# A change to a kernel

A Trainium2 kernel in Tile for eight cores. Each change is traced through the code before it is run; then its result is given, and at the end why.

## The inputs

From the reference program:

~~~python
kernel_name = 'mk_decoder_preln_d1_seqx_r8_c6dde1'
~~~

The reference program's inputs, by name, type and shape, before any split over the cores:

~~~text
x: bfloat16 [32, 64, 256]
ctx_1024: bfloat16 [32, 64, 128]
fside_BxSx2_0: bfloat16 [32, 64, 2]
L0_attn_Wq: bfloat16 [256, 2048]
L0_attn_bq: bfloat16 [2048]
L0_attn_Wk: bfloat16 [256, 128]
L0_attn_bk: bfloat16 [128]
L0_attn_Wv: bfloat16 [256, 128]
L0_attn_bv: bfloat16 [128]
L0_attn_Wo: bfloat16 [2048, 256]
L0_attn_bo: bfloat16 [256]
L0_xattn_Wq: bfloat16 [256, 256]
L0_xattn_Wkv: bfloat16 [128, 512]
L0_xattn_Wout: bfloat16 [256, 256]
L0_xattn_bout: bfloat16 [256]
L0_ffn_gate_w: bfloat16 [16, 256]
L0_ffn_expert_up_w: bfloat16 [16, 352, 256]
L0_ffn_expert_down_w: bfloat16 [16, 256, 176]
L0_ffn_shared_up_w: bfloat16 [704, 256]
L0_ffn_shared_down_w: bfloat16 [256, 352]
~~~

## The kernel

This version passes the check below.

~~~python
import math
import ml_dtypes
import numpy as np
import concourse.bass as bass
from concourse import mybir
BF = mybir.dt.bfloat16
F32 = mybir.dt.float32
ACT = mybir.ActivationFunctionType
ALU = mybir.AluOpType
AX = mybir.AxisListType
ALL = ("core_a", "core_b", "hbm")
GROUP = [list(range(8))]
MAGIC = 12582912.0
def input_shard_spec():
    return {
        "x": (ALL, None, None),
        "ctx_1024": (ALL, None, None),
        "fside_BxSx2_0": (ALL, None, None),
        "L0_ffn_expert_up_w": (ALL, None, None),
        "L0_ffn_expert_down_w": (ALL, None, None),
    }
def _consts():
    ident = np.eye(128, dtype=np.float32)
    neg = np.zeros((4, 32, 2, 2, 2, 64), np.float32)
    for g in range(4):
        for hf in range(2):
            for j in range(2):
                for i in range(2):
                    neg[g, hf * 16 + g * 4 + 2 * j + i, hf, j, i, :] = -1.0
    neg = neg.reshape(128, 512)
    sel = np.zeros((32, 4, 384), np.float32)
    for i in range(4):
        src = [2 * i] * 176 + [2 * i + 1] * 176 + [8] * 32
        for j, e in enumerate(src):
            sel[e, i, j] = 1.0
    sel = sel.reshape(32, 1536)
    bf = np.concatenate([ident, neg], axis=1).astype(ml_dtypes.bfloat16)
    sel = sel.astype(ml_dtypes.bfloat16)
    f = np.zeros((128, 36), np.float32)
    for p in range(128):
        f[p, (p % 32) // 8] = 1.0
    k = 4
    for fn in range(2):
        for ax in range(2):
            for half in range(2):
                for pr in range(2):
                    sgn = -1.0 if (fn == 0 and pr == 0) else 1.0
                    f[:, k] = sgn * (10000.0 ** (-half / 2.0)) / (2 * math.pi)
                    f[:, k + 16] = 0.25 if fn == 1 else 0.0
                    k += 1
    return bf, f, sel
def kernel(tc, ins, outs):
    nc = tc.nc
    out = outs[0]
    cb, cf, cs_ = _consts()
    cb_d = nc.inline_tensor(cb, name="k_const_bf")
    cs_d = nc.inline_tensor(cs_, name="k_const_sel")
    cf_d = nc.inline_tensor(cf, name="k_const_f32")
    MS = {mybir.EngineType.PE, mybir.EngineType.DVE, mybir.EngineType.Activation, mybir.EngineType.Pool}
    with (
        tc.sbuf_pool(name="sb", bufs=1) as sb,
        tc.sbuf_pool(name="wk", bufs=4) as wk,
        tc.psum_pool(name="psa", bufs=2) as psa,
        tc.psum_pool(name="psb", bufs=2) as psb,
        tc.psum_pool(name="psf", bufs=3) as psf,
        tc.psum_pool(name="psc", bufs=1) as psc,
        tc.manual_schedule(engines=MS),
    ):
        nps = [0]
        P = "ab"
        I32 = mybir.dt.int32
        isq8 = 1.0 / math.sqrt(8.0)
        def bank(pool, dtype=F32):
            nps[0] += 1
            p = {"a": psa, "b": psb, "f": psf}[pool]
            return p.tile([128, 512 if dtype == F32 else 1024], dtype, tag=pool, name=f"{pool}{nps[0]}")
        def S(shape, dtype, name):
            return sb.tile(shape, dtype, name=name)
        xt = S([128, 2, 256], BF, "xt")
        pos = S([128, 2, 2], BF, "pos")
        cfs = S([128, 36], F32, "cfs")
        cst = S([128, 640], BF, "cst")
        sel = S([128, 4, 384], BF, "sel")
        zt = S([128, 256], BF, "zt")
        nc.vector.memset(zt[:], 0.0)
        wkv = S([128, 2, 256], BF, "wkv")
        bcol = S([128, 2], BF, "bcol")
        bvbc = S([64, 128], BF, "bvbc")
        bobc = S([128, 256], BF, "bobc")
        boutbc = S([128, 256], BF, "boutbc")
        ctxn = S([128, 2, 128], BF, "ctxn")
        wkv2 = S([128, 512], BF, "wkv2")
        unat = S([88, 8, 256], BF, "unat")
        dnat = S([128, 2, 384], BF, "dnat")
        snat = S([32, 2, 256], BF, "snat")
        cnat = S([96, 2, 256], BF, "cnat")
        cdnat = S([128, 2, 96], BF, "cdnat")
        wo = S([128, 16, 256], BF, "wo")
        wq2 = S([128, 2, 256], BF, "wq2")
        wout = S([128, 2, 256], BF, "wout")
        gnat = S([16, 256], BF, "gnat")
        def rowbc(name, n):
            return ins[name][:].rearrange("(o n) -> o n", o=1).to_broadcast([n, ins[name].shape[0]])
        xin = ins["x"][:].flatten_outer_dims().rearrange("(t p) h -> p t h", p=128)
        shu = ins["L0_ffn_shared_up_w"][:].rearrange("(g r) h -> r g h", g=2)
        shd = ins["L0_ffn_shared_down_w"][:].rearrange("(a p) i -> p a i", p=128)
        woin = ins["L0_attn_Wo"][:].rearrange("(h p) n -> p h n", p=128)
        nc.sync.dma_start(out=xt[:], in_=xin)
        nc.scalar.dma_start(out=pos[:], in_=ins["fside_BxSx2_0"][:].flatten_outer_dims().rearrange("(t p) c -> p t c", p=128))
        nc.sync.dma_start(out=cst[:, 0:128], in_=cb_d[:, 0:128])
        nc.scalar.dma_start(out=cfs[:], in_=cf_d[:])
        nc.sync.dma_start(out=wkv[:, :, 128:256], in_=ins["L0_attn_Wv"][:].rearrange("(c p) d -> p c d", p=128))
        nc.scalar.dma_start(out=wkv[:, :, 0:128], in_=ins["L0_attn_Wk"][:].rearrange("(c p) d -> p c d", p=128))
        nc.gpsimd.dma_start(out=bcol[:, 0:1], in_=ins["L0_attn_bk"][:].rearrange("(p o) -> p o", o=1))
        nc.gpsimd.dma_start(out=bcol[:, 1:2], in_=ins["L0_attn_bv"][:].rearrange("(p o) -> p o", o=1))
        for k in range(4):
            nc.sync.dma_start(out=wo[:, k * 4 : (k + 1) * 4, :], in_=woin[:, k * 4 : (k + 1) * 4, :])
            if k == 1:
                nc.sync.dma_start(out=bvbc[:], in_=rowbc("L0_attn_bv", 64))
        nc.sync.dma_start(out=bobc[:], in_=rowbc("L0_attn_bo", 128))
        nc.sync.dma_start(out=ctxn[:], in_=ins["ctx_1024"][:].flatten_outer_dims().rearrange("(t p) c -> p t c", p=128))
        nc.sync.dma_start(out=unat[:], in_=ins["L0_ffn_expert_up_w"][:].rearrange("e (q p) h -> p (e q) h", p=88))
        pid = nc.sync.partition_id()
        nc.sync.dma_start(out=snat[:], in_=shu[bass.ds(pid * 32, 32), :, :])
        nc.sync.dma_start(out=wkv2[:], in_=ins["L0_xattn_Wkv"][:])
        nc.sync.dma_start(out=dnat[:, :, 352:384], in_=shd[:, :, bass.ds(pid * 32, 32)])
        for a in range(2):
            nc.sync.dma_start(
                out=dnat[:, a, 0:352].rearrange("p (e i) -> p e i", e=2),
                in_=ins["L0_ffn_expert_down_w"][:, a * 128 : (a + 1) * 128, :].rearrange("e p i -> p e i"),
            )
        nc.sync.dma_start(out=wq2[:], in_=ins["L0_xattn_Wq"][:].rearrange("(c p) n -> p c n", p=128))
        nc.sync.dma_start(out=cst[:, 128:640], in_=cb_d[:, 128:640])
        nc.sync.dma_start(out=wout[:], in_=ins["L0_xattn_Wout"][:].rearrange("(c p) n -> p c n", p=128))
        nc.sync.dma_start(out=boutbc[:], in_=rowbc("L0_xattn_bout", 128))
        nc.sync.dma_start(out=gnat[:], in_=ins["L0_ffn_gate_w"][:])
        nc.sync.dma_start(out=sel[0:32], in_=cs_d[:].rearrange("p (r n) -> p r n", r=4))
        ident = cst[:, 0:128]
        neg = cst[:, 128:640].rearrange("p (f j n) -> p f j n", f=2, j=2)
        vbd = [S([128, 2, 16, 18], BF, f"vbd{t}") for t in range(2)]
        cwTs = [S([128, 2, 128], BF, f"cwT{t}") for t in range(2)]
        grp = [S([128, 8], F32, f"grp{t}") for t in range(2)]
        cw = [S([128, 2, 32], BF, f"cw{t}") for t in range(2)]
        xb = S([128, 2, 256], F32, "xb")
        lnc = S([128, 2], F32, "lnc")
        nc.gpsimd.memset(lnc[:, 0:1], 1e-5)
        nc.gpsimd.memset(lnc[:, 1:2], -0.5)
        def pool_prep():
            for t in range(2):
                nc.gpsimd.memset(vbd[t][:], 0.0)
                nc.gpsimd.memset(vbd[t][0:64, :, :, 8:9], 1.0)
                nc.gpsimd.memset(vbd[t][64:128, :, :, 17:18], 1.0)
                nc.gpsimd.memset(grp[t][:], -1.0)
                nc.gpsimd.memset(cw[t][:], 0.0)
                nc.gpsimd.memset(cw[t][:, :, 8:9], 1.0)
                if t == 0:
                    nc.gpsimd.dma_start(out=cnat[:], in_=shu[256:352, :, :])
                    nc.gpsimd.dma_start(out=cdnat[:], in_=shd[:, :, 256:352])
                    nc.gpsimd.tensor_add(xb[:], xt[:], bobc[:].unsqueeze(1).to_broadcast([128, 2, 256]))
        def pool_prep2():
            for lo, hi in ((32, 64), (64, 128)):
                nc.gpsimd.memset(sel[lo:hi], 0.0)
                for t in range(2):
                    nc.gpsimd.memset(cwTs[t][lo:hi], 0.0)
        raw = S([128, 2, 16], F32, "raw")
        trn = S([128, 2, 16], F32, "trn")
        tab = S([128, 2, 2, 16, 8], BF, "tab")
        warm = S([1, 1], F32, "warm")
        bcf = S([128, 2], F32, "bcf")
        def rope_table():
            nc.vector.tensor_mul(
                raw[:].rearrange("p t (f a b) -> p t f a b", f=2, a=2),
                pos[:].unsqueeze(2).unsqueeze(4).to_broadcast([128, 2, 2, 2, 4]),
                cfs[:, 4:20].rearrange("p (f a b) -> p f a b", f=2, a=2).unsqueeze(1).to_broadcast([128, 2, 2, 2, 4]),
            )
            yield
            nc.vector.tensor_add(raw[:], raw[:], cfs[:, 20:36].unsqueeze(1).to_broadcast([128, 2, 16]))
            yield
            nc.vector.tensor_scalar(trn[:], raw[:], MAGIC, MAGIC, ALU.add, ALU.subtract)
            yield
            nc.vector.tensor_sub(raw[:], raw[:], trn[:])
            nc.scalar.activation(
                tab[:].rearrange("p t f h c -> p (t f) h c"),
                raw[:].rearrange("p t (f c) -> p (t f) c", f=2).unsqueeze(2).to_broadcast([128, 4, 16, 8]),
                ACT.Sin, scale=6.2831850,
            )
            nc.scalar.activation(warm[:], tab[0:1, 0, 0, 0, 0:1], ACT.Exp)
            yield
        def layernorm(x_ap, name, xn, pool=False):
            st = S([128, 6], F32, name + "_st")
            mv = S([128, 2], F32, name + "_mv")
            rs = S([128, 1], F32, name + "_rs")
            nc.vector.bn_stats(st[:], x_ap)
            yield
            nc.vector.bn_aggr(mv[:], st[:])
            yield
            if pool:
                ve = S([128, 1], F32, name + "_v")
                nc.gpsimd.tensor_add(ve[:], mv[:, 1:2], lnc[:, 0:1])
                nc.gpsimd.tensor_tensor(rs[:], ve[:], lnc[:, 1:2], ALU.pow)
                yield
            else:
                vv = S([128, 1], F32, name + "_v")
                y0 = S([128, 1], F32, name + "_y")
                hh = S([128, 1], F32, name + "_h")
                qq = S([128, 1], F32, name + "_q")
                nc.vector.tensor_scalar(vv[:], mv[:, 1:2], 1e-5, 64.0 / 9.0, ALU.add, ALU.mult)
                yield
                nc.vector.tensor_scalar(y0[:].bitcast(I32), vv[:].bitcast(I32), -0.5, 1597463007.0, ALU.mult, ALU.add)
                yield
                nc.vector.scalar_tensor_tensor(hh[:], y0[:], vv[:], y0[:], ALU.mult, ALU.mult)
                yield
                nc.vector.scalar_tensor_tensor(qq[:], hh[:], 10.0 / 3.0, hh[:], ALU.subtract, ALU.mult)
                yield
                nc.vector.scalar_tensor_tensor(rs[:], qq[:], 5.0, y0[:], ALU.add, ALU.mult)
                yield
            nc.vector.tensor_scalar(xn[:], x_ap, mv[:, 0:1], rs[:], ALU.subtract, ALU.mult)
            yield
        def to_T(xn, dst, pool, act=False):
            pb = bank(pool, BF)
            for c in range(2):
                nc.tensor.transpose(pb[:, c * 128 : (c + 1) * 128], xn[:, c * 128 : (c + 1) * 128], ident)
            yield
            (nc.scalar.copy if act else nc.vector.tensor_copy)(dst[:], pb[:, 0:256].rearrange("p (c n) -> p c n", c=2))
            yield
        def rope(pa, pbk, t, dst, name):
            t1 = S([128, 2, 128], BF, name + "_t1")
            t2 = S([128, 2, 128], BF, name + "_t2")
            nc.vector.tensor_mul(t1[:], pa, csT[:, t, 1, :].unsqueeze(1).to_broadcast([128, 2, 128]))
            yield
            nc.vector.tensor_mul(t2[:], pbk, csT[:, t, 0, :].unsqueeze(1).to_broadcast([128, 2, 128]))
            yield
            nc.vector.tensor_add(dst, t1[:], t2[:])
            yield
        wo2 = S([128, 8, 256], BF, "wo2")
        wos = S([128, 256], BF, "wos")
        pw = [None]
        def wo_add(k):
            nc.vector.tensor_add(wo2[:, 2 * k : 2 * k + 2, :], wo[:, 4 * k : 4 * k + 2, :], wo[:, 4 * k + 2 : 4 * k + 4, :])
        def wo_mm(k):
            if k == 0:
                pw[0] = bank("f")
            for h in range(2 * k, 2 * k + 2):
                nc.tensor.matmul(pw[0][:, 0:256], ident, wo2[:, h, :], start=(h == 0), stop=(h == 7))
            if k == 3:
                nc.scalar.copy(wos[:], pw[0][:, 0:256])
        wloc = S([128, 3, 768], BF, "wloc")
        wall = [S([128, 8, 768], BF, f"wall{j}") for j in range(3)]
        def weight_prep():
            for hf in range(2):
                pb = bank("f", BF)
                for e in range(2):
                    for q in range(4):
                        gu, k = q // 2, q % 2
                        o = gu * 384 + e * 176 + k * 88
                        nc.tensor.transpose(pb[:, o : o + 88], unat[:, e * 4 + q, hf * 128 : (hf + 1) * 128], ident[0:88, 0:88])
                for gu in range(2):
                    o = gu * 384 + 352
                    nc.tensor.transpose(pb[:, o : o + 32], snat[:, gu, hf * 128 : (hf + 1) * 128], ident[0:32, 0:32])
                nc.scalar.copy(
                    wloc[:, :, hf * 256 : (hf + 1) * 256].rearrange("p j (g n) -> p g j n", g=2),
                    pb[:, 0:768].rearrange("p (g j n) -> p g j n", g=2, j=3),
                )
                yield
            pb = bank("f", BF)
            for t in range(3):
                for a in range(2):
                    o = t * 256 + a * 128
                    nc.tensor.transpose(pb[:, o : o + 128], dnat[:, a, t * 128 : (t + 1) * 128], ident)
            nc.scalar.copy(wloc[:, :, 512:768], pb[:, 0:768].rearrange("p (j n) -> p j n", j=3))
            yield
            for j in range(3):
                with tc.collective(replica_groups=GROUP, shared_outs=[wall[j][:]], sems=1) as cc:
                    (recv,) = cc.sems
                    inc = cc.remote_dma_broadcast_einops(wall[j][:], wloc[:, j, :], remote_sem=recv, repeat="R p f -> S p R f")
                    cc.wait_inc(recv, inc, acquire=[wall[j][:]])
            yield
        cup = S([128, 384], BF, "cup")
        cdn = S([96, 256], BF, "cdn")
        gateT = S([128, 2, 16], BF, "gateT")
        def common_prep():
            pb = bank("f", BF)
            for hf in range(2):
                for gu in range(2):
                    o = (hf * 2 + gu) * 96
                    nc.tensor.transpose(pb[:, o : o + 96], cnat[:, gu, hf * 128 : (hf + 1) * 128], ident[0:96, 0:96])
            nc.scalar.copy(cup[:], pb[:, 0:384])
            pb = bank("f", BF)
            for a in range(2):
                nc.tensor.transpose(pb[0:96, a * 128 : (a + 1) * 128], cdnat[:, a, :], ident)
            nc.scalar.copy(cdn[:], pb[0:96, 0:256])
            pb = bank("f", BF)
            for c in range(2):
                nc.tensor.transpose(pb[:, c * 16 : (c + 1) * 16], gnat[:, c * 128 : (c + 1) * 128], ident[0:16, 0:16])
            nc.scalar.copy(gateT[:], pb[:, 0:32].rearrange("p (c n) -> p c n", c=2))
        def swapped(w, dst):
            wv = w.rearrange("p c (n two) -> p c n two", two=2)
            dv = dst.rearrange("p c (n two) -> p c n two", two=2)
            for i in range(2):
                nc.gpsimd.tensor_copy(dv[:, :, :, i], wv[:, :, :, 1 - i])
        csT = S([128, 2, 2, 128], BF, "csT")
        kbd = [S([128, 2, 2, 4, 64], BF, f"kbd{t}") for t in range(2)]
        wk2s = S([128, 1, 256], BF, "wk2s")
        wvs = S([128, 2, 16, 8], BF, "wvs")
        ctxT = S([128, 256], BF, "ctxT")
        wq2s = S([128, 2, 256], BF, "wq2s")
        def ctx_pre_cs():
            pb = bank("f", BF)
            for t in range(2):
                for fn in range(2):
                    o = (t * 2 + fn) * 128
                    nc.tensor.transpose(pb[:, o : o + 128], tab[:, t, fn].rearrange("p a b -> p (a b)"), ident)
            nc.scalar.copy(csT[:].rearrange("p t f n -> p (t f n)"), pb[:, 0:512])
        def ctx_swaps():
            swapped(wkv2[:, 0:256].unsqueeze(1), wk2s[:])
            swapped(wq2[:], wq2s[:])
            nc.gpsimd.tensor_copy(wvs[:], wkv2[:, 256:512].rearrange("p (n i d) -> p i n d", i=2, d=8))
        def ctx_pre():
            pb = bank("f", BF)
            for t in range(2):
                nc.tensor.transpose(pb[:, t * 128 : (t + 1) * 128], ctxn[:, t, :], ident)
            nc.scalar.copy(ctxT[:], pb[:, 0:256])
        def ctx_side(t):
            sl = slice(t * 128, (t + 1) * 128)
            pk = bank("f")
            for hf in range(2):
                nc.tensor.matmul(pk[:, hf * 128 : (hf + 1) * 128], wkv2[:, hf * 128 : (hf + 1) * 128], ctxT[:, sl], start=True, stop=True)
            for hf in range(2):
                nc.tensor.matmul(pk[:, 256 + hf * 128 : 256 + (hf + 1) * 128], wk2s[:, 0, hf * 128 : (hf + 1) * 128], ctxT[:, sl], start=True, stop=True)
            yield
            kr = S([128, 2, 128], BF, f"kr{t}")
            pk4 = pk[:].rearrange("p (s f n) -> p s f n", s=2, f=2)
            yield from rope(pk4[:, 0], pk4[:, 1], t, kr[:], f"rk{t}")
            for i in range(4):
                dst, src = kbd[t][:, :, :, i, :], kr[:].rearrange("p f (b n) -> p f b n", b=2)
                if i < 2 or t == 1:
                    nc.vector.tensor_scalar(dst, src, cfs[:, i : i + 1], None, ALU.mult)
                else:
                    nc.scalar.activation(dst, src, ACT.Copy, scale=cfs[:, i : i + 1])
            yield
        def ctx_v(t):
            pv2 = bank("f")
            for bb in range(2):
                b = t * 2 + bb
                for i in range(2):
                    nc.tensor.matmul(pv2[i * 64 : (i + 1) * 64, bb * 128 : (bb + 1) * 128], ctxT[:, b * 64 : (b + 1) * 64], wvs[:, i].rearrange("p n d -> p (n d)"), start=True, stop=True)
            for i in range(2):
                nc.scalar.copy(vbd[t][i * 64 : (i + 1) * 64, :, :, i * 9 : i * 9 + 8], pv2[i * 64 : (i + 1) * 64, 0:256].rearrange("p (b n d) -> p b n d", b=2, d=8))
        x1 = S([128, 2, 256], F32, "x1")
        x1b = S([128, 2, 256], F32, "x1b")
        x2 = S([128, 2, 256], F32, "x2")
        xn3T = [S([128, 2, 128], BF, f"xn3T{t}") for t in range(2)]
        def front(t):
            xn = S([128, 256], BF, f"xn1{t}")
            xnT = S([128, 2, 128], BF, f"xnT{t}")
            yield from layernorm(xt[:, t, :], f"ln1{t}", xn)
            yield from to_T(xn, xnT, P[t])
            pkv = bank(P[t])
            for s in (1, 0):
                for c in range(2):
                    nc.tensor.matmul(pkv[:, s * 128 : (s + 1) * 128], wkv[:, c, s * 128 : (s + 1) * 128], xnT[:, c, :], start=(c == 0), stop=(c == 1))
            yield
            kT = S([128, 128], BF, f"kT{t}")
            vT = S([128, 128], BF, f"vT{t}")
            nc.vector.tensor_scalar(vT[:], pkv[:, 128:256], bcf[:, 1:2], 1.0 / 128.0, ALU.add, ALU.mult)
            nc.vector.tensor_scalar(kT[:], pkv[:, 0:128], bcf[:, 0:1], None, ALU.add)
            yield
            pv = bank(P[t])
            for bb in range(2):
                for c in range(2):
                    nc.tensor.matmul(pv[0:64, bb * 128 : (bb + 1) * 128], xnT[:, c, bb * 64 : (bb + 1) * 64], wkv[:, c, 128:256], start=(c == 0), stop=(c == 1))
            ps = bank(P[t])
            for bb in range(2):
                nc.tensor.matmul(ps[bb * 64 : (bb + 1) * 64, 0:64], vT[:, bb * 64 : (bb + 1) * 64], kT[:, bb * 64 : (bb + 1) * 64], start=True, stop=True)
            yield
            nmx = S([128, 1], F32, f"nmx{t}")
            nc.vector.tensor_reduce(nmx[:], ps[:, 0:64], AX.X, ALU.max, negate=True)
            pr = S([128, 64], BF, f"pr{t}")
            rsum = S([128, 1], F32, f"rsum{t}")
            nc.scalar.activation(pr[:], ps[:, 0:64], ACT.Exp, bias=nmx[:], accum_out=rsum[:])
            vn = S([64, 2, 128], BF, f"vn{t}")
            nc.vector.tensor_add(vn[:], pv[0:64, 0:256].rearrange("p (b d) -> p b d", b=2), bvbc[:].unsqueeze(1).to_broadcast([64, 2, 128]))
            yield
            pb = bank(P[t], BF)
            nc.tensor.transpose(pb[0:64, 0:128], pr[:], ident)
            yield
            pT = S([64, 128], BF, f"pT{t}")
            nc.vector.tensor_copy(pT[:], pb[0:64, 0:128])
            rin = S([128, 1], F32, f"rin{t}")
            nc.vector.reciprocal(rin[:], rsum[:])
            yield
            po = bank(P[t])
            for bb in range(2):
                nc.tensor.matmul(po[:, bb * 64 : (bb + 1) * 64], vn[:, bb, :], pT[:, bb * 64 : (bb + 1) * 64], start=True, stop=True)
            yield
            oT = S([128, 128], BF, f"oT{t}")
            nc.vector.tensor_copy(oT[:], po[:, 0:128])
            yield
            pwo = bank(P[t])
            nc.tensor.matmul(pwo[:, 0:256], oT[:], wos[:], start=True, stop=True)
            yield
            nc.vector.scalar_tensor_tensor(x1[:, t, :], pwo[:, 0:256], rin[:], xb[:, t, :], ALU.mult, ALU.add)
            nc.gpsimd.tensor_add(x1b[:, t, :], x1[:, t, :], boutbc[:])
            yield
        pms = [["a", "a", "b", "b"], ["b", "b", "b", "b"]]
        def cross(t):
            xn = S([128, 256], BF, f"xn2{t}")
            xnT = S([128, 2, 128], BF, f"xn2T{t}")
            yield from layernorm(x1[:, t, :], f"ln2{t}", xn)
            yield from to_T(xn, xnT, "af"[t], act=t == 1)
            pq = bank("af"[t])
            for s, w in ((0, wq2), (1, wq2s)):
                for hf in range(2):
                    o = s * 256 + hf * 128
                    for c in range(2):
                        nc.tensor.matmul(pq[:, o : o + 128], w[:, c, hf * 128 : (hf + 1) * 128], xnT[:, c, :], start=(c == 0), stop=(c == 1))
            yield
            qr = S([128, 2, 128], BF, f"qr{t}")
            pq4 = pq[:].rearrange("p (s f n) -> p s f n", s=2, f=2)
            yield from rope(pq4[:, 0], pq4[:, 1], t, qr[:], f"rq{t}")
            mx = S([128, 2, 4, 4], BF, f"mx{t}")
            for gs in [(0, 1, 2, 3)] if t == 0 else [(0, 1), (2, 3)]:
                pm = {g: bank(pms[t][g]) for g in gs}
                for bb in range(2):
                    for hf in range(2):
                        for g in gs:
                            r0 = g * 32
                            nc.tensor.matmul(
                                pm[g][bb * 64 : (bb + 1) * 64, hf * 256 : (hf + 1) * 256],
                                qr[r0 : r0 + 32, hf, bb * 64 : (bb + 1) * 64],
                                kbd[t][r0 : r0 + 32, hf, bb].rearrange("p i n -> p (i n)"),
                                start=True, stop=True,
                            )
                yield
                for g in gs:
                    nc.vector.tensor_reduce(mx[:, :, g, :], pm[g][:].rearrange("p (f i n) -> p f i n", f=2, i=4), AX.X, ALU.max)
                    yield
            pl, plv = {}, {}
            def p2_logits(gs):
                for g in gs:
                    pl[g] = bank(pms[t][g])
                    plv[g] = pl[g][:].rearrange("p (f j n) -> p f j n", f=2, j=2)
                first = True
                for hf in range(2):
                    for j in range(2):
                        for bb in range(2):
                            for g in gs:
                                r0 = g * 32
                                nc.tensor.matmul(
                                    plv[g][:, hf, j, bb * 64 : (bb + 1) * 64],
                                    kbd[t][r0 : r0 + 32, hf, bb, 2 * j : 2 * j + 2, :].rearrange("p i n -> p (i n)"),
                                    qr[r0 : r0 + 32, hf, bb * 64 : (bb + 1) * 64],
                                    start=first, stop=False, skip_group_check=True,
                                )
                            first = False
            def p2_max(gs):
                for hf in range(2):
                    for j in range(2):
                        for g in gs:
                            r0 = g * 32
                            nc.tensor.matmul(plv[g][:, hf, j, :], neg[r0 : r0 + 32, hf, j, :], mT[r0 : r0 + 32, :], start=False, stop=(hf == 1 and j == 1), skip_group_check=True)
                for g in gs:
                    e_ = S([128, 2, 2, 128], BF, f"e{t}{g}")
                    nc.scalar.activation(e_[:], plv[g], ACT.Exp, scale=isq8)
                    ex.append(e_)
            ex = []
            mT = S([128, 128], BF, f"mT{t}")
            if t == 0:
                p2_logits((0, 1))
            pb = bank("f" if t == 0 else "b")
            for g in range(4):
                nc.tensor.matmul(pb[g * 32 : (g + 1) * 32, 0:128], mx[:].rearrange("p f g i -> p (f g i)"), ident, start=True, stop=True)
            yield
            nc.vector.tensor_copy(mT[:], pb[:, 0:128])
            if t == 1:
                p2_logits((0, 1))
            p2_max((0, 1))
            yield
            p2_logits((2, 3))
            p2_max((2, 3))
            yield
            pa = bank(P[t])
            pav = pa[:, 0:288].rearrange("p (n c) -> p n c", c=18)
            for g in range(4):
                for bb in range(2):
                    for hf in range(2):
                        for j in range(2):
                            pair = hf * 8 + g * 2 + j
                            nc.tensor.matmul(pav[bb * 64 : (bb + 1) * 64, pair, :], ex[g][:, hf, j, bb * 64 : (bb + 1) * 64], vbd[t][:, bb, pair, :], start=True, stop=True)
                yield
            pav4 = pa[:, 0:288].rearrange("p (n c) -> p n c", c=9)
            ri = S([128, 32], F32, f"ri{t}")
            nc.vector.reciprocal(ri[:], pav4[:, :, 8])
            yield
            at = S([128, 256], BF, f"at{t}")
            nc.vector.tensor_mul(at[:].rearrange("p (n d) -> p n d", d=8), pav4[:, :, 0:8], ri[:].unsqueeze(2).to_broadcast([128, 32, 8]))
            yield
            atT = S([128, 2, 128], BF, f"atT{t}")
            yield from to_T(at, atT, P[t])
            px = bank(P[t])
            for c in range(2):
                nc.tensor.matmul(px[:, 0:256], atT[:, c, :], wout[:, c, :], start=(c == 0), stop=(c == 1))
            yield
            nc.vector.tensor_add(x2[:, t, :], px[:, 0:256], x1b[:, t, :])
            yield
            xn3 = S([128, 256], BF, f"xn3{t}")
            yield from layernorm(x2[:, t, :], f"ln3{t}", xn3, pool=(t == 0))
            yield from to_T(xn3, xn3T[t], P[t])
        def route(t):
            xnT = xn3T[t]
            pg = bank(P[t])
            for c in range(2):
                nc.tensor.matmul(pg[:, 0:16], xnT[:, c, :], gateT[:, c, :], start=(c == 0), stop=(c == 1))
            yield
            gmx = S([128, 1], F32, f"gmx{t}")
            nc.vector.tensor_reduce(gmx[:], pg[:, 0:16], AX.X, ALU.max, negate=True)
            ge = S([128, 16], F32, f"ge{t}")
            gs = S([128, 1], F32, f"gs{t}")
            nc.scalar.activation(ge[:], pg[:, 0:16], ACT.Exp, bias=gmx[:], accum_out=gs[:])
            yield
            nc.vector.tensor_reduce(grp[t][:, 0:4], ge[:].rearrange("p (g e) -> p g e", g=4), AX.X, ALU.max)
            yield
            g8 = S([128, 8], F32, f"g8{t}")
            nc.vector.max(g8[:], grp[t][:])
            yield
            mk = S([128, 16], F32, f"mk{t}")
            nc.vector.scalar_tensor_tensor(
                mk[:].rearrange("p (g e) -> p g e", g=4), grp[t][:, 0:4].unsqueeze(2).to_broadcast([128, 4, 4]), g8[:, 1:2],
                ge[:].rearrange("p (g e) -> p g e", g=4), ALU.is_ge, ALU.mult)
            yield
            k8 = S([128, 8], F32, f"k8{t}")
            nc.vector.max(k8[:], mk[:])
            yield
            wsel = S([128, 16], F32, f"wsel{t}")
            ws = S([128, 1], F32, f"ws{t}")
            nc.vector.scalar_tensor_tensor(wsel[:], mk[:], k8[:, 3:4], mk[:], ALU.is_ge, ALU.mult, accum_out=ws[:])
            yield
            den = S([128, 1], F32, f"den{t}")
            nc.vector.scalar_tensor_tensor(den[:], gs[:], 1e-20, ws[:], ALU.mult, ALU.add)
            yield
            rden = S([128, 1], F32, f"rden{t}")
            nc.vector.reciprocal(rden[:], den[:])
            yield
            nc.vector.tensor_scalar(cw[t][:, :, 0:8], wsel[:].rearrange("p (g e) -> p g e", g=2), rden[:], None, ALU.mult)
            yield
            pb = bank(P[t], BF)
            for h in range(2):
                nc.tensor.transpose(pb[0:32, h * 128 : (h + 1) * 128], cw[t][:, h, :], ident)
            yield
            nc.vector.tensor_copy(cwTs[t][0:32], pb[0:32, 0:256].rearrange("p (h n) -> p h n", h=2))
            yield
        acc = psc.tile([128, 512], F32, name="acc")
        y = [S([128, 256], BF, f"y{t}") for t in range(2)]
        def warm_pe(n):
            for _ in range(2 * n):
                nc.tensor.matmul(acc[:, 256:512], zt[:, 0:128], zt[:, 0:256], start=True, stop=True)
        class Ffn:
            def __init__(self, t):
                self.t, self.x, self.cw = t, xn3T[t], cwTs[t]
                self.ac = acc[:, t * 256 : (t + 1) * 256]
                self.pool = ["ffa", "fba"][t]
                self.sgs, self.pu, self.th, self.pg, self.su, self.cs, self.hd = {}, {}, {}, {}, {}, {}, {}
            def common(self):
                pgu = self.pgu = bank("af"[self.t])
                for gu in range(2):
                    for c in range(2):
                        nc.tensor.matmul(pgu[0:96, gu * 128 : (gu + 1) * 128], cup[:, c * 192 + gu * 96 : c * 192 + (gu + 1) * 96], self.x[:, c, :], start=(c == 0), stop=(c == 1))
                self.thc = wk.tile([96, 128], F32, name="thc", tag="thc")
                nc.scalar.activation(self.thc[:], pgu[0:96, 0:128], ACT.Tanh, scale=0.5)
            def common_silu(self):
                pgu = self.pgu
                sg = wk.tile([96, 128], BF, name="sgc", tag="sgc")
                nc.vector.scalar_tensor_tensor(sg[:], self.thc[:], 1.0, pgu[0:96, 0:128], ALU.add, ALU.mult)
                self.hc = S([96, 128], BF, f"hc{self.t}")
                nc.vector.scalar_tensor_tensor(self.hc[:], sg[:], 0.5, pgu[0:96, 128:256], ALU.mult, ALU.mult)
            def common_down(self):
                nc.tensor.matmul(self.ac, self.hc[:], cdn[:], start=True, stop=False)
            def up(self, k):
                j, rs = k // 2, range(k % 2 * 4, k % 2 * 4 + 4)
                for gu in range(2):
                    pt = bank(self.pool[gu])
                    for i, r in enumerate(rs):
                        for c in range(2):
                            o = c * 256 + gu * 128
                            nc.tensor.matmul(pt[:, i * 128 : (i + 1) * 128], wall[j][:, r, o : o + 128], self.x[:, c, :], start=(c == 0), stop=(c == 1))
                    if gu == 0:
                        self.pg[k] = pt
                        if self.t == 1 and k >= 2:
                            self.th[k] = wk.tile([128, 512], BF, name="sl", tag="sl")
                            nc.scalar.activation(self.th[k][:], pt[:], ACT.Silu)
                        else:
                            self.th[k] = wk.tile([128, 512], F32, name="th", tag="th")
                            nc.scalar.activation(self.th[k][:], pt[:], ACT.Tanh, scale=0.5)
                    else:
                        self.pu[k] = pt
            def sg(self, k):
                if self.t == 1 and k >= 2:
                    self.sgs[k] = self.th[k]
                    return
                self.sgs[k] = wk.tile([128, 512], BF, name="sg", tag="sg")
                nc.vector.scalar_tensor_tensor(self.sgs[k][:], self.th[k][:], 1.0, self.pg[k][:], ALU.add, ALU.mult)
            def mulu(self, k):
                self.su[k] = wk.tile([128, 512], BF, name="su", tag="su")
                nc.vector.scalar_tensor_tensor(self.su[k][:], self.sgs[k][:], 1.0 if self.t == 1 and k >= 2 else 0.5, self.pu[k][:], ALU.mult, ALU.mult)
            def silu(self, k):
                self.sg(k)
                self.mulu(k)
            def comb(self, k):
                j, h = k // 2, k % 2
                pc = bank(self.pool[2])
                for i in range(4):
                    nc.tensor.matmul(pc[:, i * 128 : (i + 1) * 128], sel[:, i, j * 128 : (j + 1) * 128], self.cw[:, h, :], start=True, stop=True)
                self.cs[k] = wk.tile([128, 512], BF, name="cs", tag="cs")
                nc.scalar.copy(self.cs[k][:], pc[:])
            def mix(self, k):
                self.hd[k] = wk.tile([128, 512], BF, name="hd", tag="hd")
                (nc.vector if self.t else nc.gpsimd).tensor_mul(self.hd[k][:], self.su[k][:], self.cs[k][:])
            def down(self, k):
                j, rs = k // 2, range(k % 2 * 4, k % 2 * 4 + 4)
                for i, r in enumerate(rs):
                    nc.tensor.matmul(self.ac, self.hd[k][:, i * 128 : (i + 1) * 128], wall[j][:, r, 512:768], start=False, stop=(k == 5 and i == 3))
            def finish(self):
                nc.vector.tensor_add(y[self.t][:], self.ac, x2[:, self.t, :])
        every = [S([128, 8, 256], BF, f"every{t}") for t in range(2)]
        def gather(t):
            with tc.collective(replica_groups=GROUP, shared_outs=[every[t][:]], sems=1) as cc:
                (recv,) = cc.sems
                inc = cc.remote_dma_broadcast_einops(every[t][:], y[t][:], remote_sem=recv, repeat="R p f -> S p R f")
                cc.wait_inc(recv, inc, acquire=[every[t][:]])
            nc.sync.dma_start(
                out=out[:].flatten_outer_dims().rearrange("(r t p) h -> t p r h", t=2, p=128)[t],
                in_=every[t][:],
            )
        def go(g, n=1):
            for _ in range(n):
                next(g, None)
        def alt(g, n, h, m=1):
            for _ in range(n):
                go(g)
                go(h, m)
        fA, fB, R = front(0), front(1), rope_table()
        X, Y = cross(0), cross(1)
        W = weight_prep()
        c0, c1 = ctx_side(0), ctx_side(1)
        RA, FA = route(0), Ffn(0)
        RB, FB = route(1), Ffn(1)
        pool_prep()
        warm_pe(10)
        go(fA)
        alt(R, 4, fA)
        go(fB)
        go(fA); go(fB); go(fA); go(fB); go(fA)
        nc.vector.tensor_copy(bcf[:], bcol[:])
        go(fA)
        go(fB, 3)
        warm_pe(1)
        go(fA)
        go(fA)
        go(fB, 2)
        go(fB)
        go(fA)
        go(fB)
        warm_pe(1)
        go(fA)
        wo_add(0)
        go(fA)
        go(fB)
        wo_mm(0)
        wo_add(1)
        go(fA)
        go(fA)
        wo_mm(1)
        go(fA)
        go(fB)
        wo_add(2)
        go(fA)
        go(fB)
        wo_mm(2)
        wo_add(3)
        wo_mm(3)
        go(fB)
        ctx_swaps()
        ctx_pre_cs()
        go(fA, 2)
        ctx_pre()
        go(fB)
        go(W, 2)
        go(X, 2)
        go(fB)
        go(fB)
        go(X, 2)
        go(c0)
        go(W, 1)
        go(X, 1)
        go(fB)
        go(fB)
        go(X, 3)
        go(fB)
        pool_prep2()
        warm_pe(1)
        go(X, 1)
        go(c0, 1)
        go(Y, 1)
        warm_pe(1)
        go(X, 1)
        go(X, 1)
        go(c0, 1)
        go(Y, 1)
        go(c0, 1)
        go(Y, 1)
        go(c0, 1)
        go(W)
        warm_pe(3)
        go(X, 1)
        go(Y, 1)
        go(X, 1)
        go(Y, 1)
        go(X, 1)
        go(X, 1)
        go(Y, 3)
        go(Y, 2)
        common_prep()
        ctx_v(0)
        go(Y, 1)
        warm_pe(3)
        go(X, 4)
        go(X, 1)
        go(Y, 2)
        go(c1)
        go(X, 2)
        go(Y, 1)
        go(c1, 4)
        ctx_v(1)
        go(X, 1)
        warm_pe(1)
        go(X, 1)
        warm_pe(1)
        go(X, 1)
        go(Y, 1)
        go(X, 1)
        go(X, 2)
        go(Y, 1)
        warm_pe(1)
        go(X, 1)
        warm_pe(1)
        go(X, 1)
        go(Y, 1)
        go(X, 1)
        go(X, 1)
        go(Y, 1)
        warm_pe(5)
        go(X, 3)
        go(Y, 1)
        go(X, 1)
        go(X, 1)
        go(Y, 1)
        warm_pe(1)
        go(X, 1)
        go(RA, 1)
        go(RA, 1)
        go(Y, 1)
        FA.common()
        go(Y, 1)
        FA.up(0)
        go(RA, 2)
        go(Y, 1)
        FA.common_silu()
        go(RA, 2)
        FA.up(1)
        FA.common_down()
        FA.sg(0)
        go(RA, 4)
        FA.mulu(0)
        go(Y, 2)
        go(RA, 2)
        FA.comb(0)
        FA.mix(0)
        go(Y, 2)
        FA.sg(1)
        go(Y, 2)
        FA.up(2)
        FA.mulu(1)
        FA.comb(1)
        FA.mix(1)
        go(Y, 1)
        FA.down(0)
        FA.sg(2)
        go(Y, 1)
        go(Y, 1)
        FA.up(3)
        FA.mulu(2)
        FA.comb(2)
        FA.mix(2)
        go(Y, 1)
        FA.down(1)
        go(Y, 3)
        FA.sg(3)
        go(Y, 2)
        FA.up(4)
        FA.comb(3)
        FA.down(2)
        go(Y, 3)
        FA.mulu(3)
        FA.mix(3)
        go(Y, 1)
        FA.sg(4)
        go(Y, 1)
        go(RB, 2)
        FA.up(5)
        go(RB, 2)
        FA.mulu(4)
        FA.comb(4)
        FA.mix(4)
        FA.down(3)
        go(RB, 4)
        FB.common()
        FB.up(0)
        FA.sg(5)
        go(RB, 2)
        FA.comb(5)
        FA.down(4)
        go(RB, 2)
        FA.mulu(5)
        FA.mix(5)
        FB.common_silu()
        FB.up(1)
        FB.silu(0)
        FB.comb(0)
        FB.mix(0)
        FA.down(5)
        FB.common_down()
        FB.silu(1)
        FB.up(2)
        FA.finish()
        gather(0)
        FB.comb(1)
        FB.mix(1)
        FB.down(0)
        for k in range(2, 6):
            FB.silu(k)
            if k < 5:
                FB.up(k + 1)
            FB.comb(k)
            FB.mix(k)
            FB.down(k - 1)
        FB.down(5)
        FB.finish()
        gather(1)
~~~

## The check

Each version is built for the chip and then run in the instruction-level simulator with its race detector on. The run must end, and the outputs must be finite and agree with the reference within bounds. A version can fail by a data race, a semaphore race, a deadlock, NaN or inf, wrong values, a read of memory that it has not written, or a refusal by the build. The simulator fills memory that was never written with NaN and refuses most reads of bytes that still belong to an earlier tile. Tile gives a tile its slot at its first write; tiles of one tag take their slots in the order in which the code first writes them, while other ready work may be reordered; a deadlock over slots is found when the kernel is built.

## Change 1, to the kernel above

~~~diff
--- before.py
+++ after.py
@@ -142,9 +142,10 @@
         grp = [S([128, 8], F32, f"grp{t}") for t in range(2)]
         cw = [S([128, 2, 32], BF, f"cw{t}") for t in range(2)]
         xb = S([128, 2, 256], F32, "xb")
-        lnc = S([128, 2], F32, "lnc")
+        lnc = S([128, 3], F32, "lnc")
         nc.gpsimd.memset(lnc[:, 0:1], 1e-5)
         nc.gpsimd.memset(lnc[:, 1:2], -0.5)
+        nc.gpsimd.memset(lnc[:, 2:3], math.e)
         def pool_prep():
             for t in range(2):
                 nc.gpsimd.memset(vbd[t][:], 0.0)
@@ -269,11 +270,12 @@
                     nc.tensor.transpose(pb[:, o : o + 128], dnat[:, a, t * 128 : (t + 1) * 128], ident)
             nc.scalar.copy(wloc[:, :, 512:768], pb[:, 0:768].rearrange("p (j n) -> p j n", j=3))
             yield
-            for j in range(3):
-                with tc.collective(replica_groups=GROUP, shared_outs=[wall[j][:]], sems=1) as cc:
-                    (recv,) = cc.sems
-                    inc = cc.remote_dma_broadcast_einops(wall[j][:], wloc[:, j, :], remote_sem=recv, repeat="R p f -> S p R f")
-                    cc.wait_inc(recv, inc, acquire=[wall[j][:]])
+            with tc.collective(replica_groups=GROUP, shared_outs=[w[:] for w in wall], sems=3) as cc:
+                incs = []
+                for j in range(3):
+                    incs.append(cc.remote_dma_broadcast_einops(wall[j][:], wloc[:, j, :], remote_sem=cc.sems[j], repeat="R p f -> S p R f"))
+                for j in range(3):
+                    cc.wait_inc(cc.sems[j], incs[j], acquire=[wall[j][:]])
             yield
         cup = S([128, 384], BF, "cup")
         cdn = S([96, 256], BF, "cdn")
@@ -516,7 +518,12 @@
             nc.vector.tensor_reduce(gmx[:], pg[:, 0:16], AX.X, ALU.max, negate=True)
             ge = S([128, 16], F32, f"ge{t}")
             gs = S([128, 1], F32, f"gs{t}")
-            nc.scalar.activation(ge[:], pg[:, 0:16], ACT.Exp, bias=gmx[:], accum_out=gs[:])
+            if t == 0:
+                nc.scalar.activation(ge[:], pg[:, 0:16], ACT.Exp, bias=gmx[:], accum_out=gs[:])
+            else:
+                gx = S([128, 16], F32, "gx")
+                nc.vector.tensor_scalar(gx[:], pg[:, 0:16], gmx[:], None, ALU.add)
+                nc.gpsimd.tensor_tensor(ge[:], lnc[:, 2:3].to_broadcast([128, 16]), gx[:], ALU.pow)
             yield
             nc.vector.tensor_reduce(grp[t][:, 0:4], ge[:].rearrange("p (g e) -> p g e", g=4), AX.X, ALU.max)
             yield
@@ -535,6 +542,8 @@
             ws = S([128, 1], F32, f"ws{t}")
             nc.vector.scalar_tensor_tensor(wsel[:], mk[:], k8[:, 3:4], mk[:], ALU.is_ge, ALU.mult, accum_out=ws[:])
             yield
+            if t == 1:
+                nc.vector.tensor_reduce(gs[:], ge[:], AX.X, ALU.add)
             den = S([128, 1], F32, f"den{t}")
             nc.vector.scalar_tensor_tensor(den[:], gs[:], 1e-20, ws[:], ALU.mult, ALU.add)
             yield
@@ -557,18 +566,26 @@
         class Ffn:
             def __init__(self, t):
                 self.t, self.x, self.cw = t, xn3T[t], cwTs[t]
+                self.k0 = [2, 0][t]
                 self.ac = acc[:, t * 256 : (t + 1) * 256]
                 self.pool = ["ffa", "fba"][t]
                 self.sgs, self.pu, self.th, self.pg, self.su, self.cs, self.hd = {}, {}, {}, {}, {}, {}, {}
             def common(self):
-                pgu = self.pgu = bank("af"[self.t])
+                pgu = self.pgu = bank("a")
                 for gu in range(2):
                     for c in range(2):
                         nc.tensor.matmul(pgu[0:96, gu * 128 : (gu + 1) * 128], cup[:, c * 192 + gu * 96 : c * 192 + (gu + 1) * 96], self.x[:, c, :], start=(c == 0), stop=(c == 1))
                 self.thc = wk.tile([96, 128], F32, name="thc", tag="thc")
-                nc.scalar.activation(self.thc[:], pgu[0:96, 0:128], ACT.Tanh, scale=0.5)
+                if self.t == 0:
+                    nc.scalar.activation(self.thc[:], pgu[0:96, 0:128], ACT.Tanh, scale=0.5)
+                else:
+                    nc.scalar.activation(self.thc[:], pgu[0:96, 0:128], ACT.Silu)
             def common_silu(self):
                 pgu = self.pgu
+                if self.t == 1:
+                    self.hc = S([96, 128], BF, "hc1")
+                    nc.vector.tensor_mul(self.hc[:], self.thc[:], pgu[0:96, 128:256])
+                    return
                 sg = wk.tile([96, 128], BF, name="sgc", tag="sgc")
                 nc.vector.scalar_tensor_tensor(sg[:], self.thc[:], 1.0, pgu[0:96, 0:128], ALU.add, ALU.mult)
                 self.hc = S([96, 128], BF, f"hc{self.t}")
@@ -585,7 +602,7 @@
                             nc.tensor.matmul(pt[:, i * 128 : (i + 1) * 128], wall[j][:, r, o : o + 128], self.x[:, c, :], start=(c == 0), stop=(c == 1))
                     if gu == 0:
                         self.pg[k] = pt
-                        if self.t == 1 and k >= 2:
+                        if k >= self.k0:
                             self.th[k] = wk.tile([128, 512], BF, name="sl", tag="sl")
                             nc.scalar.activation(self.th[k][:], pt[:], ACT.Silu)
                         else:
@@ -594,14 +611,14 @@
                     else:
                         self.pu[k] = pt
             def sg(self, k):
-                if self.t == 1 and k >= 2:
+                if k >= self.k0:
                     self.sgs[k] = self.th[k]
                     return
                 self.sgs[k] = wk.tile([128, 512], BF, name="sg", tag="sg")
                 nc.vector.scalar_tensor_tensor(self.sgs[k][:], self.th[k][:], 1.0, self.pg[k][:], ALU.add, ALU.mult)
             def mulu(self, k):
                 self.su[k] = wk.tile([128, 512], BF, name="su", tag="su")
-                nc.vector.scalar_tensor_tensor(self.su[k][:], self.sgs[k][:], 1.0 if self.t == 1 and k >= 2 else 0.5, self.pu[k][:], ALU.mult, ALU.mult)
+                nc.vector.scalar_tensor_tensor(self.su[k][:], self.sgs[k][:], 1.0 if k >= self.k0 else 0.5, self.pu[k][:], ALU.mult, ALU.mult)
             def silu(self, k):
                 self.sg(k)
                 self.mulu(k)
@@ -614,7 +631,7 @@
                 nc.scalar.copy(self.cs[k][:], pc[:])
             def mix(self, k):
                 self.hd[k] = wk.tile([128, 512], BF, name="hd", tag="hd")
-                (nc.vector if self.t else nc.gpsimd).tensor_mul(self.hd[k][:], self.su[k][:], self.cs[k][:])
+                (nc.vector if self.t or k == 5 else nc.gpsimd).tensor_mul(self.hd[k][:], self.su[k][:], self.cs[k][:])
             def down(self, k):
                 j, rs = k // 2, range(k % 2 * 4, k % 2 * 4 + 4)
                 for i, r in enumerate(rs):
@@ -805,26 +822,27 @@
         go(Y, 1)
         FA.sg(4)
         go(Y, 1)
-        go(RB, 2)
+        go(RB, 1)
         FA.up(5)
-        go(RB, 2)
+        go(RB, 1)
         FA.mulu(4)
         FA.comb(4)
         FA.mix(4)
         FA.down(3)
-        go(RB, 4)
         FB.common()
         FB.up(0)
+        go(RB, 2)
         FA.sg(5)
+        go(RB, 6)
+        FA.mulu(5)
+        FA.down(4)
         go(RB, 2)
         FA.comb(5)
-        FA.down(4)
-        go(RB, 2)
-        FA.mulu(5)
-        FA.mix(5)
         FB.common_silu()
         FB.up(1)
-        FB.silu(0)
+        FB.sg(0)
+        FA.mix(5)
+        FB.mulu(0)
         FB.comb(0)
         FB.mix(0)
         FA.down(5)
~~~

### Trace

1. The diff in order.
 - `lnc` grows to [128, 3], with a Pool memset of column 2 to `math.e`.
 - Three collectives with `sems=1` become one with `sems=3`: three broadcasts from `wloc` into `wall[j]`, then three waits.
 - `route(1)` replaces the ScalarE Exp by `gx` (DVE, PSUM to SBUF) and a Pool `pow` into `ge`; `gs` comes from a DVE reduce before `den`.
 - `Ffn` gets `k0 = [2, 0][t]`, which picks Silu (tag `sl`) or tanh (tags `th`, `sg`) and the factor in `mulu`.
 - `common` always takes tag `a`; for t=1 it uses Silu and one `tensor_mul`.
 - `mix(5)` of FA moves to DVE.
 - The schedule around RB, FA(4..5) and FB(0) is reordered.

2. `lnc`. Column 2 is written on all 128 partitions by `nc.gpsimd.memset(lnc[:, 2:3], math.e)` before any generator runs. Columns 0 and 1 keep their writers and readers. The read `lnc[:, 2:3].to_broadcast([128, 16])` is a zero step over a written column.

3. Collective. Could one wait be met by another broadcast's arrivals? Broadcast j uses `remote_sem=cc.sems[j]`, its increment is kept in `incs[j]`, and the wait is `cc.wait_inc(cc.sems[j], incs[j], acquire=[wall[j][:]])`. For j=0, 1, 2 the semaphores are distinct and each is waited on once with its own count, so no arrival counts toward another wait. The Trainium skill's DMA page warns against several DMAs in flight sharing one semaphore; here each has its own.
 The sources are `wloc[:, j, :]`, filled by three scalar copies: columns 0:256, 256:512 and 512:768 for all j. They precede the collective and `wloc` is never rewritten. All three `wall` tensors are in `shared_outs` and each is acquired before `up` or `down` reads it. The inner code of the collective is not printed; the visible lines are consistent.

4. `go(W)` trips. `weight_prep` yields after hf=0, hf=1, the down block and the collective. The calls `go(W, 2)`, `go(W, 1)`, `go(W)` still give four, so the broadcasts are issued, well before `FA.up(0)`.

5. `route(1)` operands. `gx` reads PSUM `pg` and an SBUF scalar `gmx` on DVE: one PSUM tensor. `gmx` is the negated maximum, so ADD gives x − max ≤ 0. Pool reads `lnc` and `gx`, both SBUF, so the rule that Pool cannot touch PSUM holds. `pow(e, gx)` lies in [0, 1] with a positive base: no NaN. `pow` on Pool in fp32 already serves `rs`.
 Who writes `gs` now? `accum_out` is gone for t=1, but `nc.vector.tensor_reduce(gs[:], ge[:], AX.X, ALU.add)` stands just before `den` reads it. The sum over 16 equals the old accumulation. The two are neighbours on DVE, and Tile emits the semaphore for that dependence.

6. RB trips. Segments: 1 pg, 2 gmx/gx/ge, 3 grp, 4 g8, 5 mk, 6 k8, 7 wsel, 8 gs/den, 9 rden, 10 cw, 11 transposes, 12 `cwTs` copy. The calls are 1+1+2+6+2 = 12. `FB.comb(0)` and everything else reading `cwTs[1]` comes after segment 12. `cross(1)` has 43 segments, and the go count reaches 43 at the `go(Y, 1)` after `FA.sg(4)`, so `xn3T[1]` is written before `RB` starts and before `FB.common`.

7. Tag `f`, 3 slots. At `FA.up(5)` `pu[4]` is still live; `pg[4]` is released by ACT's Silu and `pu[3]` by `mulu(3)`, so pg5 and pu5 have slots. `FB.up(0)` needs one: `mulu(4)` came before. `FB.up(1)` gate: `pg5` was released by Silu and `mulu(5)` came before. In the middle, `up(3)` finds pu2 live and the other two free. `up(1)` makes a fourth tile, and its wait is on DVE's `sg(0)`/`mulu(0)`: `sg(0)` needs only th0 and pg0, both from earlier PE and ACT work, so no cycle arises.

8. Tag `a`, 2 slots. FB's `pgu` comes between comb4 and comb5. comb3 is released by ACT's copy. comb5 takes comb4's slot after `cs[4]`, while `pgu` lives until `common_silu`. `FB.comb(0)` comes after that and after the cs5 copy is queued. No wait points backward.

9. Tag `b`, 2 slots. RB `pg` is released in segment 2; `FB.up(0)` puts pu0 in the slot of Y's earlier tile. Segment 11's `pb` takes the `pg` slot and is released by segment 12. pu1 in `FB.up(1)` then takes that slot while pu0 waits for `mulu(0)`; pu2 comes after `mulu(0)`.

10. Queue cycle? PE `down(4)` needs hd4 from Pool; Pool's `mix(4)` needs su4 (DVE, before RB segment 3) and cs4 (ACT, before thc). Pool's `pow` in front of it needs only gx. DVE `mix(5)` needs cs5, from PE comb5 after segment 11, whose `cw` DVE wrote earlier. All edges run forward.

11. `wk` tags, 4 buffers: `sl` holds at most sl5, FB0 and FB1 together; `su`, `cs` and `hd` hold FA's last and FB's first. They fit.

12. Values. For k ≥ k0, Silu(x)·u has factor 1.0; FA 0 and 1 keep tanh with 0.5. FB common is Silu·up with one PSUM input. No leftover `k >= 2` test remains.

13. Accumulator bank. By the Trainium skill's PSUM page, a start clears the bits of the whole bank on its quadrants, so `FB.common_down` must follow FA's last matmul. The order is still `FA.down(5)`, then `FB.common_down`; `FA.down(4)` precedes both, and the last `warm_pe` precedes `FA.common_down`. FA's sum is intact.

14. Forecast. No fault was found. The riskiest new access is the three waits of the merged collective, closed by the separate `cc.sems[j]` and `incs[j]`; the slot reorder closes by steps 7 to 10. A pass is expected, with residual doubt over the unseen collective code.

Verdict before the run: it passes the check (chance of passing: 85 in 100).

### Result

The version passed the check.

## Why change 1 passed

A near version deadlocked:

~~~text
concourse.bass_interp.DeadlockException: Deadlock detected!
Tile b82_1225 (needed by I-1226, InstMatmult from kernel.py::549) is waiting for a slot of tag 'b' of pool 'psb' (bufs=2); all of that tag's slots are held by b79_1175, b81_1193.
If the tiles on a line above must be live at the same time, raise bufs= for their tag or give some of them another tag.
Core 0, ins I-1227, InstMatmult from kernel.py::549 deadlocked waiting for instruction I-1226, InstMatmult from kernel.py::549 to start in instruction I-1227
Core 0, ins I-1228, InstTensorCopy from kernel.py::551 deadlocked waiting for instruction I-1227, InstMatmult from kernel.py::549 to complete in instruction I-1228
[cut]
~~~

From that version to this one (the hunks that bear on the fault; 6 others are left out):

~~~diff
--- before.py
+++ after.py
@@ -559,16 +567,24 @@
             def __init__(self, t):
                 self.t, self.x, self.cw = t, xn3T[t], cwTs[t]
+                self.k0 = [2, 0][t]
                 self.ac = acc[:, t * 256 : (t + 1) * 256]
                 self.pool = ["ffa", "fba"][t]
                 self.sgs, self.pu, self.th, self.pg, self.su, self.cs, self.hd = {}, {}, {}, {}, {}, {}, {}
             def common(self):
-                pgu = self.pgu = bank("ab"[self.t])
+                pgu = self.pgu = bank("a")
                 for gu in range(2):
                     for c in range(2):
                         nc.tensor.matmul(pgu[0:96, gu * 128 : (gu + 1) * 128], cup[:, c * 192 + gu * 96 : c * 192 + (gu + 1) * 96], self.x[:, c, :], start=(c == 0), stop=(c == 1))
                 self.thc = wk.tile([96, 128], F32, name="thc", tag="thc")
-                nc.scalar.activation(self.thc[:], pgu[0:96, 0:128], ACT.Tanh, scale=0.5)
+                if self.t == 0:
+                    nc.scalar.activation(self.thc[:], pgu[0:96, 0:128], ACT.Tanh, scale=0.5)
+                else:
+                    nc.scalar.activation(self.thc[:], pgu[0:96, 0:128], ACT.Silu)
             def common_silu(self):
                 pgu = self.pgu
+                if self.t == 1:
+                    self.hc = S([96, 128], BF, "hc1")
+                    nc.vector.tensor_mul(self.hc[:], self.thc[:], pgu[0:96, 128:256])
+                    return
                 sg = wk.tile([96, 128], BF, name="sgc", tag="sgc")
                 nc.vector.scalar_tensor_tensor(sg[:], self.thc[:], 1.0, pgu[0:96, 0:128], ALU.add, ALU.mult)
~~~

The version could most easily have broken in tag `b`, which has two slots. The schedule, like the one before the change, runs `FB.common()` and `FB.up(0)` before the transposes of `route(1)`, which write `pb = bank(P[t], BF)`, a tag `b` tile for t=1. `FB.up(0)` puts its up half in `b` (`self.pool` is "fba") and holds it until `FB.mulu(0)`, further down the code. One slot is left for the transposes, and it stays free because `pgu = self.pgu = bank("a")` keeps the common tile out of `b`.

The near version has `bank("ab"[self.t])` there, so `b` for t=1. Counting `bank` calls gives `b79` for `pgu`, an `f` tile, `b81` for the up half and `b82` for the transposes; the message names the holders `b79` and `b81`. `b79` is freed by `common_silu`, `b81` by `mulu(0)`. Both run on DVE behind the copy I-1228, which waits for the transposes I-1226 and I-1227. The rule, from the message and the code: a tile waits until a holder's last reader has run, and here both last readers were queued behind that tile's own reader.

In `a`, `pgu` takes a slot already freed by the ACT copy of `FA.comb(3)`, and `FA.comb(5)` takes that of `FA.comb(4)`.

The trace in hindsight. The forecast was right. Steps 8 and 9 decided it: step 8 places `pgu` between `FA.comb(4)` and `FA.comb(5)` in `a`, and step 9 leaves `b` to `pu0` and the transposes. Neither says that `pgu` in `b` would close a cycle. Recounted: 43 segments of `cross(1)` ending at the `go(Y, 1)` after `FA.sg(4)`, 12 trips of RB as 1+1+2+6+2, and four trips of W. Step 3 rested on unprinted collective code; as settled, `cc.wait_inc` only declares a count, and readers of each `wall[j]` wait for it. The pass settles that doubt for the simulator; the chip was not run.

To carry over. When a change moves a tile to another tag, or issues a helper's matmuls before another generator's, list per PSUM tag which tiles are still unread at each new bank, and, where they hold all of that tag's slots, check that at least one holder's last reader is not queued behind the reader of the new tile.
